# Expert (MoE) phase: routing steps moved by a slot, first gate spread moved later, and weight splitting reordered and started earlier

A Trainium2 kernel in raw Bass, reviewed for correctness before it was run.

## The reference

~~~python
import numpy as np
import jax
import jax.numpy as jnp
def _softmax(x, axis=-1):
    return jax.nn.softmax(x, axis=axis)
def _gelu(x):
    return jax.nn.gelu(x, approximate=True)
def _silu(x):
    return jax.nn.silu(x)
def _sigmoid(x):
    return jax.nn.sigmoid(x)
def _layernorm(x, axis=-1, eps=1e-05):
    m = jnp.mean(x, axis=axis, keepdims=True)
    v = jnp.var(x, axis=axis, keepdims=True)
    return (x - m) / jnp.sqrt(v + eps)
def _scatter_add(tgt, idx, src, axis=0):
    return tgt.at[idx].add(src)
def _segment_sum(src, seg, n):
    return jax.ops.segment_sum(src, seg, n)
kernel_name = 'mk_seq_preln_d1_jaxref_r8_f3d498'
def setup_inputs(seed: int=0):
    np.random.seed(seed)
    _w = jnp.asarray
    def _L0_attn_setup():
        import jax, jax.numpy as jnp
        import numpy as np
        DIM_IN, DIM_K, DIM_V, N_QUERY = (128, 128, 128, 8)
        def _kaiming_uniform(key, shape):
            fan_in = shape[-2] if len(shape) > 1 else shape[-1]
            gain = 1.0 / np.sqrt(3.0)
            bound = gain * np.sqrt(3.0 / fan_in)
            return jax.random.uniform(key, shape, jnp.float32, -bound, bound)
        key = jax.random.key(seed)
        kx, kq, kk, kv, ko = jax.random.split(key, 5)
        x = jax.random.normal(kx, (4, 256, DIM_IN), dtype=jnp.float32)
        proj_q = _kaiming_uniform(kq, (N_QUERY, DIM_IN, DIM_K))
        proj_k = _kaiming_uniform(kk, (DIM_IN, DIM_K))
        proj_v = _kaiming_uniform(kv, (DIM_IN, DIM_V))
        proj_o = _kaiming_uniform(ko, (N_QUERY, DIM_IN, DIM_V))
        return {'x': x, 'proj_q': proj_q, 'proj_k': proj_k, 'proj_v': proj_v, 'proj_o': proj_o}
    _L0_attn_in = _L0_attn_setup()
    def _L0_ffn_setup():
        import jax, jax.numpy as jnp
        import numpy as np
        EMBED = 128
        D_FF = 4 * EMBED
        N_EXPERTS = 8
        TOP_K = 2
        B, S = (2, 128)
        key = jax.random.key(seed)
        ks = jax.random.split(key, 10)
        sc_d = 1.0 / np.sqrt(EMBED)
        sc_h = 1.0 / np.sqrt(D_FF)
        return {'inputs': jax.random.normal(ks[0], (B, S, EMBED), jnp.float32), 'rw1': jax.random.normal(ks[1], (EMBED, D_FF), jnp.float32) * sc_d, 'rb1': jnp.zeros((D_FF,), jnp.float32), 'rw2': jax.random.normal(ks[2], (D_FF, N_EXPERTS), jnp.float32) * sc_h, 'rb2': jnp.zeros((N_EXPERTS,), jnp.float32), 'W1': jax.random.normal(ks[3], (N_EXPERTS, EMBED, D_FF), jnp.float32) * sc_d, 'b1': jnp.zeros((N_EXPERTS, D_FF), jnp.float32), 'W2': jax.random.normal(ks[4], (N_EXPERTS, D_FF, EMBED), jnp.float32) * sc_h, 'b2': jnp.zeros((N_EXPERTS, EMBED), jnp.float32)}
    _L0_ffn_in = _L0_ffn_setup()
    _d = {'L0_attn_x': _L0_attn_in['x'], 'L0_attn_proj_q': _L0_attn_in['proj_q'], 'L0_attn_proj_k': _L0_attn_in['proj_k'], 'L0_attn_proj_v': _L0_attn_in['proj_v'], 'L0_attn_proj_o': _L0_attn_in['proj_o'], 'L0_ffn_rw1': _L0_ffn_in['rw1'], 'L0_ffn_rb1': _L0_ffn_in['rb1'], 'L0_ffn_rw2': _L0_ffn_in['rw2'], 'L0_ffn_rb2': _L0_ffn_in['rb2'], 'L0_ffn_W1': _L0_ffn_in['W1'], 'L0_ffn_b1': _L0_ffn_in['b1'], 'L0_ffn_W2': _L0_ffn_in['W2'], 'L0_ffn_b2': _L0_ffn_in['b2']}
    _x0 = _d['L0_attn_x']
    _d['L0_attn_x'] = jax.random.normal(jax.random.fold_in(jax.random.key(seed), 1), (2, 2048, 128), dtype=_x0.dtype)
    del _x0
    return _d
def reference(L0_attn_x, L0_attn_proj_q, L0_attn_proj_k, L0_attn_proj_v, L0_attn_proj_o, L0_ffn_rw1, L0_ffn_rb1, L0_ffn_rw2, L0_ffn_rb2, L0_ffn_W1, L0_ffn_b1, L0_ffn_W2, L0_ffn_b2):
    def _L0_attn_ref(x, proj_q, proj_k, proj_v, proj_o):
        import jax, jax.numpy as jnp
        import numpy as np
        DIM_IN, DIM_K, DIM_V, N_QUERY = (128, 128, 128, 8)
        def _kaiming_uniform(key, shape):
            fan_in = shape[-2] if len(shape) > 1 else shape[-1]
            gain = 1.0 / np.sqrt(3.0)
            bound = gain * np.sqrt(3.0 / fan_in)
            return jax.random.uniform(key, shape, jnp.float32, -bound, bound)
        Q = jnp.einsum('bnd,hdk->bhnk', x, proj_q)
        K = jnp.einsum('bmd,dk->bmk', x, proj_k)
        V = jnp.einsum('bmd,dv->bmv', x, proj_v)
        logits = jnp.einsum('bhnk,bmk->bhnm', Q, K)
        weights = jax.nn.softmax(logits, axis=-1)
        O = jnp.einsum('bhnm,bmv->bhnv', weights, V)
        Y = jnp.einsum('bhnv,hdv->bnd', O, proj_o)
        return Y
    def _L0_ffn_ref(inputs, rw1, rb1, rw2, rb2, W1, b1, W2, b2):
        import jax, jax.numpy as jnp
        import numpy as np
        EMBED = 128
        D_FF = 4 * EMBED
        N_EXPERTS = 8
        TOP_K = 2
        B, S = (2, 128)
        Bb, Ss, D = inputs.shape
        T = Bb * Ss
        xf = inputs.reshape(T, D)
        score = jax.nn.relu(xf @ rw1 + rb1) @ rw2 + rb2
        _, topi = jax.lax.top_k(score, TOP_K)
        mask = jnp.zeros(score.shape, bool).at[jnp.arange(T)[:, None], topi].set(True)
        gate = jax.nn.softmax(jnp.where(mask, score, -jnp.inf), axis=-1)
        out = jnp.zeros_like(xf)
        for e in range(N_EXPERTS):
            h = jax.nn.relu(xf @ W1[e] + b1[e])
            y = h @ W2[e] + b2[e]
            out = out + gate[:, e:e + 1] * y
        return out.reshape(Bb, Ss, D)
    x = L0_attn_x
    x = x + _L0_attn_ref(_layernorm(x, axis=-1), L0_attn_proj_q, L0_attn_proj_k, L0_attn_proj_v, L0_attn_proj_o)
    x = x + _L0_ffn_ref(_layernorm(x, axis=-1), L0_ffn_rw1, L0_ffn_rb1, L0_ffn_rw2, L0_ffn_rb2, L0_ffn_W1, L0_ffn_b1, L0_ffn_W2, L0_ffn_b2)
    return x
_drawn_inputs = setup_inputs
def setup_inputs(seed=0):
    import zlib
    import numpy as np
    out = dict(_drawn_inputs(seed))
    spreads = {'L0_ffn_rb1': (0.0, 0.1),
     'L0_ffn_rb2': (0.0, 0.1),
     'L0_ffn_b1': (0.0, 0.1),
     'L0_ffn_b2': (0.0, 0.1)}
    factors = {}
    for name, (base, spread) in spreads.items():
        noise = np.random.default_rng([zlib.crc32(name.encode()), seed]).standard_normal(out[name].shape)
        drawn = base * np.exp(spread * noise) if base else spread * noise
        out[name] = jnp.asarray(drawn.astype(out[name].dtype))
    for name, factor in factors.items():
        out[name] = (out[name] * factor).astype(out[name].dtype)
    return out
~~~

## The kernel before

This version passed the check below.

Parts that the change does not touch are left out, as marked.

~~~python
import numpy as np
B, N, D = 2, 2048, 128
HEADS = 8
P = 128
EPS = 1e-5
FF = 512
EXPERTS = 8
CH = 512
TPC = CH // P
TPB = N // P
CPB = N // CH
GPB = CPB * HEADS
TILES = B * TPB
CHUNKS = B * CPB
FT = FF // P
HI, LO = 0, 1
NB = (EXPERTS + 1) * FT
GR = 64
def attention(nc, t, rt):
    import concourse.bass as bass
    from concourse import mybir
    from contextlib import ExitStack
    f32, f32r = mybir.dt.float32, mybir.dt.float32r
    ALU, ACT, AX = mybir.AluOpType, mybir.ActivationFunctionType, mybir.AxisListType
    ds = bass.ds
    x_sb, ident = t["x_sb"], t["ident"]
    SP = 96
    YW = D + 2
    AHEAD = 3
    PV_LAG = 3
    AT_COPY, AT_O, AT_Y, AT_G, AT_MAX = 4, 3, 6, 10, 14
    PREP = 5
    AT_XT = ((4, 13), (3, 1), (3, 13), (2, 1))
    AT_VHI = ((4, 11), (4, 15), (3, 3), (3, 7))
    AT_VLO = ((3, 8), (2, 8), (1, 2), (1, 8))
    AT_WO, AT_M, AT_FIRST_VLO = 1, 6, (None, 5, 9, 11)
    AT_RT_BN, AT_RT_NORM, AT_RT_RW = (2, 0), (2, 10), (2, 8)
    AT_RT_XT, AT_RT_R, AT_RT_S, AT_RT_ST = (1, 0), ((1, 3), (1, 4), (1, 5), (1, 6)), (1, 8), (1, 10)
    AT_RT_G = (1, 11)
    AT_NORM = 5
    with ExitStack() as ctx:
        def sb(name, shape, dt=f32):
            return ctx.enter_context(nc.sbuf_tensor(name, shape, dt))
        def pb(name, shape):
            return ctx.enter_context(nc.psum_tensor(name, shape, f32))
        def sem(name):
            return ctx.enter_context(nc.semaphore(name))
# ... lines 48 to 114 left out
        def _(sp):
# ... lines 116 to 128 left out
            for row in (0, GR // 2):
                sp.dma_start(t["b2_raw"][row:row + EXPERTS, :], t["b2"]).then_inc(s_ffn, 16)
            sp.dma_start(t["w1_raw"][:, :, :], t["W1"].rearrange("e d f -> d e f")).then_inc(s_ffn, 16)
            sp.wait_ge(s_ffn, 8 * 16)
        @block.gpsimd
# ... lines 134 to 186 left out
        def _(act):
# ... lines 188 to 246 left out
            def phase(G, p, first=False, following=True, queries=True, prep=0, togo=0):
                q = 1 - p
                for s in range(TPB):
# ... lines 250 to 252 left out
                    if s == AT_COPY and following:
                        copy_q_hi(G + 1, q)
                    if s == AT_G and queries:
                        new_queries_hi(G + 2, p)
                    if s == AT_MAX and following:
# ... lines 258 to 266 left out
                    for c in range(CPB):
                        if prep and (togo, s) == AT_VHI[c]:
                            val_hi(prep, c)
                        if prep and (togo, s - 1) == AT_XT[c]:
                            xt_hi(prep, c)
            xt_hi(0, 0)
# ... lines 273 to 294 left out
        def _(dve):
            def low(out, x, hi):
                return dve.tensor_tensor(out, x, hi.bitcast(f32), ALU.subtract)
            dve.wait_ge(s_pick, 1)
            dve.memset(m_hl[SP:SP + 1, HI, :, D:D + 1].bitcast(f32), 1.0).then_inc(s_pick, 1)
# ... lines 300 to 361 left out
            def add_eps(b):
                dve.wait_ge(s_mv, b + 1)
                dve.tensor_scalar(mv[:, :, 1], mv[:, :, 1], EPS, None, ALU.add).then_inc(s_ve, 1)
            def normalise(b, n):
                dve.wait_ge(s_rstd, b + 1)
                last = dve.tensor_scalar(xn[:, n, :], x_sb[:, b * TPB + n, :],
# ... lines 368 to 381 left out
            def prepare(b, togo, s):
# ... lines 383 to 389 left out
                if 0 <= n < TPB:
                    normalise(b, n)
                if n > 0 and n % TPC == 0 and n <= TPB:
                    set_one(b, n // TPC - 1)
                for c in range(CPB):
                    if (togo, s) == AT_VLO[c]:
                        val_lo(b, c)
                    if (togo, s - 2) == AT_XT[c]:
                        key_lo(b, c)
            steps = routing_vector(dve, rt, x_sb)
            def route(togo, s):
# ... lines 401 to 403 left out
                if togo == AT_RT_NORM[0] and 0 <= s - AT_RT_NORM[1] < TPC:
                    steps.normalise(0, s - AT_RT_NORM[1])
                if before == AT_RT_RW:
                    dve.wait_ge(rt.s_rwhi, 1)
# ... lines 408 to 416 left out
            def phase(G, p, tile0, first=False, following=True, queries=True, prep=0, togo=0):
                q = 1 - p
                for s in range(TPB):
# ... lines 420 to 434 left out
                    if s == AT_Y and not first:
                        y_add(G - 1, tile0)
                    if s == AT_G and queries:
                        new_queries_lo(G + 2, p)
                    if first and s == AT_WO + 2:
# ... lines 440 to 457 left out
            for c in range(CPB):
                for n in range(c * TPC, (c + 1) * TPC):
                    normalise(0, n)
                set_one(0, c)
                if c == 1:
# ... lines 463 to 498 left out
        def _(pe):
# ... lines 500 to 593 left out
            def phase(batches, G, p, head, col, first=False, following=True, queries_=True,
# ... lines 595 to 597 left out
                for s in range(TPB):
# ... lines 599 to 614 left out
                    for c in range(CPB):
                        if prep and (togo, s) == AT_XT[c]:
                            if s > AT_G:
                                pe.wait_ge(s_nlo, G + 3)
                            else:
# ... lines 620 to 625 left out
                    if s == AT_Y and not first:
# ... lines 627 to 630 left out
                        project(G - 1, head)
                    if s == AT_G and queries_:
                        if first:
                            pe.wait_ge(s_mlo, 1)
# ... lines 635 to 687 left out
def routing_store(nc, ctx):
# ... lines 689 to 691 left out
    def sb(name, shape, dt=f32):
        return ctx.enter_context(nc.sbuf_tensor(name, shape, dt))
    def sem(name):
        return ctx.enter_context(nc.semaphore(name))
# ... lines 696 to 715 left out
    rt.mask = sb("mask", [P, TPC, EXPERTS])
    rt.shifted = sb("shifted", [P, TPC, EXPERTS])
    rt.e8 = sb("e8", [P, TPC, EXPERTS])
    rt.em = sb("em", [P, TPC, EXPERTS])
    rt.gsum = sb("gsum", [P, TPC])
    rt.grcp = sb("grcp", [P, TPC])
    rt.gpad = sb("gpad", [P, TPC, P])
    rt.gT = sb("gT", [GR, 2, CH], f32r)
    rt.s_pad, rt.s_io, rt.s_pass = sem("gpad_cleared"), sem("iota_ready"), sem("passed2")
    rt.s_bt, rt.s_bias = sem("bias_transposed"), sem("bias_ready")
    rt.s_rwhi, rt.s_rwlo = sem("rw1_hi"), sem("rw1_lo")
    rt.s_bn, rt.s_mv, rt.s_ve = sem("bn_stats2"), sem("mean_var2"), sem("var_eps2")
    rt.s_rstd, rt.s_xn = sem("rstd_ready2"), sem("xn_ready2")
    rt.s_xt, rt.s_xhi, rt.s_xlo = sem("x_transposed"), sem("chunk_hi"), sem("chunk_lo")
    rt.s_r, rt.s_rh = sem("router_z"), sem("router_h")
    rt.s_s, rt.s_sT, rt.s_st = sem("router_scores"), sem("sT_ready"), sem("scores_transposed")
    rt.s_s8, rt.s_top = sem("scores_ready"), sem("top_ready")
    rt.s_idx, rt.s_idf = sem("idx_ready"), sem("idxf_ready")
    rt.s_eq, rt.s_mask, rt.s_sh = sem("equal_ready"), sem("mask_ready"), sem("shifted_ready")
    rt.s_e8, rt.s_em, rt.s_gs = sem("gate_exp"), sem("gate_masked"), sem("gate_sum")
    rt.s_gr, rt.s_g = sem("gate_rcp"), sem("gates_ready")
    rt.s_gt, rt.s_ghi, rt.s_glo = sem("gates_transposed"), sem("gT_hi"), sem("gT_lo")
    return rt
def routing_gpsimd(pool, rt, mhalf):
    from concourse import mybir
    def power(C):
        pool.wait_ge(rt.s_ve, C + 1)
        pool.tensor_tensor(rt.rstd[:, :], rt.mv[:, :, 1], mhalf[:, 0:TPC],
                           mybir.AluOpType.pow).then_inc(rt.s_rstd, 1)
    return power
def routing_scalar(act, rt):
    from concourse import mybir
    ACT = mybir.ActivationFunctionType
    steps = Store()
    def x_hi(C, q):
        act.wait_ge(rt.s_xt, C + 1)
        act.activation(rt.xT_hl[:, q, HI, :], rt.mb[:, 0, :], ACT.Copy).then_inc(rt.s_xhi, 1)
    def router_h(C, f):
        act.wait_ge(rt.s_r, C * FT + f + 1)
        act.activation(rt.rh[:, f, :], rt.mb[:, f % 2, :], ACT.Relu,
                       bias=rt.biasT[:, EXPERTS * FT + f:EXPERTS * FT + f + 1]).then_inc(rt.s_rh, 1)
    def score(C):
        act.wait_ge(rt.s_s, C + 1)
        act.activation(rt.sT[:, :], rt.mb[0:EXPERTS, 0, :], ACT.Copy).then_inc(rt.s_sT, 1)
    def gate_exp(C):
        act.wait_ge(rt.s_sh, C + 1)
        act.activation(rt.e8[:, :, :], rt.shifted[:, :, :], ACT.Exp).then_inc(rt.s_e8, 1)
    def gate_hi(C, q):
        act.wait_ge(rt.s_gt, C + 1)
        act.activation(rt.gT[:, q, :], rt.mb[0:GR, 1, :], ACT.Copy).then_inc(rt.s_ghi, 1)
    steps.x_hi = x_hi
    steps.router_h = router_h
    steps.score = score
    steps.gate_exp = gate_exp
    steps.gate_hi = gate_hi
    return steps
def routing_vector(dve, rt, x_sb):
    import concourse.bass as bass
    from concourse import mybir
    f32 = mybir.dt.float32
    ALU, AX = mybir.AluOpType, mybir.AxisListType
    ds = bass.ds
    steps = Store()
    def low(out, x, hi, done):
        dve.tensor_tensor(out, x, hi.bitcast(f32), ALU.subtract).then_inc(done, 1)
    def tile(C, u):
        return x_sb[:, ds(C * TPC + u, 1), :].rearrange("p a d -> p (a d)")
    def moments(C, step):
        if step == 0:
            for u in range(TPC):
                last = dve.bn_stats(rt.bn[:, u, :], tile(C, u))
            last.then_inc(rt.s_bn, 1)
        if step == 1:
            dve.wait_ge(rt.s_bn, C + 1)
            dve.sem_inc(rt.s_pass, 1)
            for u in range(TPC):
                last = dve.bn_aggr(rt.mv[:, u, :], rt.bn[:, u, :])
            last.then_inc(rt.s_mv, 1)
        if step == 2:
            dve.wait_ge(rt.s_mv, C + 1)
            dve.tensor_scalar(rt.mv[:, :, 1], rt.mv[:, :, 1], EPS, None, ALU.add).then_inc(rt.s_ve, 1)
    def normalise(C, u):
        if u == 0:
            dve.wait_ge(rt.s_rstd, C + 1)
        dve.tensor_scalar(rt.xn[:, u * D:(u + 1) * D], tile(C, u), rt.mv[:, u, 0:1],
                          rt.rstd[:, u:u + 1], ALU.subtract, ALU.mult).then_inc(rt.s_xn, 1)
    def x_lo(C, q):
        dve.wait_ge(rt.s_xhi, C + 1)
        low(rt.xT_hl[:, q, LO, :], rt.mb[:, 0, :], rt.xT_hl[:, q, HI, :], rt.s_xlo)
    def over(a):
        return a.to_broadcast([P, TPC, EXPERTS])
    def gates(C, step):
        if step == 0:
            dve.wait_ge(rt.s_st, C + 1)
            dve.tensor_tensor(rt.s8[:, :, :], rt.mb[:, 1, 0:TPC * EXPERTS]
                              .rearrange("p (u e) -> p u e", u=TPC),
                              rt.rb2[:, :].rearrange("p (a e) -> p a e", a=1)
                              .to_broadcast([P, TPC, EXPERTS]), ALU.add).then_inc(rt.s_s8, 1)
        if step == 1:
            dve.wait_ge(rt.s_s8, C + 1)
            dve.sem_inc(rt.s_pass, 1)
            for u in range(TPC):
                last = dve.max(rt.top[:, u, :], rt.s8[:, u, :])
            last.then_inc(rt.s_top, 1)
        if step == 2:
            dve.wait_ge(rt.s_top, C + 1)
            dve.tensor_tensor(rt.shifted[:, :, :], rt.s8[:, :, :], over(rt.top[:, :, 0:1]),
                              ALU.subtract).then_inc(rt.s_sh, 1)
            for u in range(TPC):
                last = dve.max_index(rt.idx[:, u, :], rt.top[:, u, :], rt.s8[:, u, :])
            last.then_inc(rt.s_idx, 1)
        if step == 3:
            dve.wait_ge(rt.s_idx, C + 1)
            dve.tensor_copy(rt.idxf[:, :, :], rt.idx[:, :, :]).then_inc(rt.s_idf, 1)
        if step == 4:
            dve.wait_ge(rt.s_idf, C + 1)
            dve.tensor_tensor(rt.is0[:, :, :], rt.iota[:, :, :], over(rt.idxf[:, :, 0:1]), ALU.is_equal)
            dve.tensor_tensor(rt.is1[:, :, :], rt.iota[:, :, :], over(rt.idxf[:, :, 1:2]),
                              ALU.is_equal).then_inc(rt.s_eq, 1)
        if step == 5:
            dve.wait_ge(rt.s_eq, C + 1)
            dve.tensor_tensor(rt.mask[:, :, :], rt.is0[:, :, :], rt.is1[:, :, :],
                              ALU.add).then_inc(rt.s_mask, 1)
        if step == 6:
            dve.wait_ge(rt.s_e8, C + 1)
            dve.wait_ge(rt.s_mask, C + 1)
            dve.tensor_tensor(rt.em[:, :, :], rt.e8[:, :, :], rt.mask[:, :, :], ALU.mult).then_inc(rt.s_em, 1)
        if step == 7:
            dve.wait_ge(rt.s_em, C + 1)
            dve.tensor_reduce(rt.gsum[:, :], rt.em[:, :, :], AX.X, ALU.add).then_inc(rt.s_gs, 1)
        if step == 8:
            dve.wait_ge(rt.s_gs, C + 1)
            dve.reciprocal(rt.grcp[:, :], rt.gsum[:, :]).then_inc(rt.s_gr, 1)
        if step == 9:
            dve.wait_ge(rt.s_gr, C + 1)
            r = rt.grcp[:, :].rearrange("p (u a) -> p u a", a=1)
            dve.tensor_tensor(rt.gpad[:, :, 0:EXPERTS], rt.em[:, :, :], over(r), ALU.mult)
            dve.tensor_tensor(rt.gpad[:, :, 32:32 + EXPERTS], rt.em[:, :, :], over(r),
                              ALU.mult).then_inc(rt.s_g, 1)
    def gate_lo(C, q):
        dve.wait_ge(rt.s_ghi, C + 1)
        rows = slice(32, 32 + EXPERTS)
        low(rt.gT[rows, q, :], rt.mb[rows, 1, :], rt.gT[rows, q, :], rt.s_glo)
    steps.moments = moments
    steps.normalise = normalise
    steps.x_lo = x_lo
    steps.gates = gates
    steps.gate_lo = gate_lo
    return steps
def routing_tensor(pe, rt, ident):
    steps = Store()
    def product(out, lhs, rhs, start, stop):
        pe.matmul(out, lhs(HI), rhs(HI), start=start, stop=False)
        pe.matmul(out, lhs(HI), rhs(LO), start=False, stop=False)
        return pe.matmul(out, lhs(LO), rhs(HI), start=False, stop=stop)
    def x_transposes(C):
        pe.wait_ge(rt.s_xn, (C + 1) * TPC)
        for u in range(TPC):
            last = pe.transpose(rt.mb[:, 0, u * P:(u + 1) * P], rt.xn[:, u * D:(u + 1) * D], ident[:, :])
        last.then_inc(rt.s_xt, 1)
    def router(C, q, f):
        if f == 0:
            pe.wait_ge(rt.s_xlo, C + 1)
        if f >= 2:
            pe.wait_ge(rt.s_rh, C * FT + f - 1)
        product(rt.mb[:, f % 2, :], lambda a: rt.rw1_hl[:, a, f * P:(f + 1) * P],
                lambda a: rt.xT_hl[:, q, a, :], True, True).then_inc(rt.s_r, 1)
    def score(C):
        pe.wait_ge(rt.s_rh, (C + 1) * FT)
        for f in range(FT):
            last = pe.matmul(rt.mb[0:EXPERTS, 0, :], rt.rw2[:, f, :], rt.rh[:, f, :],
                             start=f == 0, stop=f == FT - 1)
        last.then_inc(rt.s_s, 1)
    def score_transposes(C):
        pe.wait_ge(rt.s_sT, C + 1)
        pe.sem_inc(rt.s_pass, 1)
        for u in range(TPC):
            last = pe.transpose(rt.mb[:, 1, u * EXPERTS:(u + 1) * EXPERTS],
                                rt.sT[:, u * P:(u + 1) * P], ident[0:EXPERTS, 0:EXPERTS])
        last.then_inc(rt.s_st, 1)
    def gate_transposes(C):
        pe.wait_ge(rt.s_g, C + 1)
        for u in range(TPC):
            last = pe.transpose(rt.mb[:, 1, u * P:(u + 1) * P], rt.gpad[:, u, :], ident[:, :])
        last.then_inc(rt.s_gt, 1)
    steps.x_transposes = x_transposes
    steps.router = router
    steps.score = score
    steps.score_transposes = score_transposes
    steps.gate_transposes = gate_transposes
    return steps
def experts(nc, t, rt):
    import concourse.bass as bass
    from concourse import mybir
    from contextlib import ExitStack
    f32, f32r, u32 = mybir.dt.float32, mybir.dt.float32r, mybir.dt.uint32
    ALU, ACT, AX = mybir.AluOpType, mybir.ActivationFunctionType, mybir.AxisListType
    ds = bass.ds
    x_sb, ident = t["x_sb"], t["ident"]
    w1_raw, b2_raw = t["w1_raw"], t["b2_raw"]
    SLOTS = EXPERTS * FT
    LAG = 5
    RING = 8
    AT_XT, AT_R, AT_S, AT_ST, AT_G, AT_GT = 10, (12, 13, 15, 16), 18, 20, 21, 28
    with ExitStack() as ctx:
        def sb(name, shape, dt=f32):
            return ctx.enter_context(nc.sbuf_tensor(name, shape, dt))
        def pb(name, shape):
            return ctx.enter_context(nc.psum_tensor(name, shape, f32))
        def sem(name):
            return ctx.enter_context(nc.semaphore(name))
        w1_hl = sb("w1_hl", [P, 2, EXPERTS, FF], f32r)
        w2_hl = sb("w2_hl", [P, 2, EXPERTS, FF], f32r)
        b2_hl = sb("b2_hl", [GR, 2, D], f32r)
        w2_raw = sb("w2_raw", [P, EXPERTS, FF])
        mhalf = sb("mhalf2", [P, TPC])
        rt.xn = sb("xn2", [P, CH])
        rt.sT = sb("sT", [EXPERTS, CH])
        biasT, xT_hl, gT, sel = rt.biasT, rt.xT_hl, rt.gT, rt.sel
        gbc = sb("gbc", [P, 2, CH])
        tt = sb("tt", [P, 4, CH])
        h_hl = sb("h_hl", [P, RING, 2, CH], f32r)
        y_sb = sb("y_sb", [P, CH])
        zb = pb("zb", [P, 4, CH])
        yb = pb("yb", [P, CH])
        gb = pb("gb", [P, CH])
        rt.mb = mb = pb("mb", [P, 2, CH])
        s_mh, s_w2a, s_w2b = sem("mhalf_ready2"), sem("w2_first_loaded"), sem("w2_loaded")
        s_b2hi, s_b2lo = sem("b2_hi"), sem("b2_lo")
        s_w1hi, s_w1lo, s_w2hi, s_w2lo = sem("w1_hi"), sem("w1_lo"), sem("w2_hi"), sem("w2_lo")
        s_gb, s_gbc = sem("gate_spread"), sem("gbc_ready")
        s_z, s_tt, s_hhi, s_hlo, s_w2 = (sem(n) for n in (
            "z_done", "tt_ready", "h_hi", "h_lo", "second_done"))
        s_y, s_ysb, s_yt, s_yadd = sem("y_chunk"), sem("y_in_sbuf"), sem("y_transposed"), sem("y_added2")
        s_out = sem("out_stored")
        block = ctx.enter_context(nc.Block())
        @block.sync
        def _(sp):
            w2 = w2_raw[:, :, :].rearrange("p e (f d) -> p (e f) d", f=FT)
            src = t["W2"].rearrange("e (f p) d -> p (e f) d", p=P)
            sp.dma_start(w2[:, 0:FT, :], src[:, 0:FT, :]).then_inc(s_w2a, 16)
            sp.dma_start(w2[:, FT:, :], src[:, FT:, :]).then_inc(s_w2b, 16)
            out = t["out"].rearrange("b n d -> (b n) d")
            with sp.Fori(0, CHUNKS) as c:
                sp.wait_ge(s_yadd, c + 1)
                sp.dma_start(out[ds(c * CH, CH), :].rearrange("(u p) d -> p u d", p=P),
                             x_sb[:, ds(c * TPC, TPC), :]).then_inc(s_out, 16)
            sp.wait_ge(s_out, 16 * CHUNKS)
        @block.gpsimd
        def _(pool):
            pool.memset(mhalf[:, :], -0.5).then_inc(s_mh, 1)
            pool.wait_ge(s_mh, 1)
            power = routing_gpsimd(pool, rt, mhalf)
            for e in range(1, EXPERTS + 1):
                for raw, hl, hi, lo, expert in ((w2_raw, w2_hl, s_w2hi, s_w2lo, e - 1),
                                                (w1_raw, w1_hl, s_w1hi, s_w1lo, e)):
                    if expert < EXPERTS:
                        pool.wait_ge(hi, expert + 1)
                        pool.tensor_tensor(hl[:, LO, expert, :], raw[:, expert, :],
                                           hl[:, HI, expert, :].bitcast(f32),
                                           ALU.subtract).then_inc(lo, 1)
                if e == 2:
                    power(1)
            with pool.Fori(2, CHUNKS) as c:
                power(c)
        @block.scalar
        def _(act):
            steps = routing_scalar(act, rt)
            def gate_copy(C, e):
                act.wait_ge(s_gb, C * EXPERTS + e + 1)
                act.activation(gbc[:, e % 2, :], gb[:, :], ACT.Copy).then_inc(s_gbc, 1)
            def w1_hi(e):
                act.activation(w1_hl[:, HI, e, :], w1_raw[:, e, :], ACT.Copy).then_inc(s_w1hi, 1)
            def w2_hi(e):
                act.wait_ge(s_w2a if e == 0 else s_w2b, 16)
                act.activation(w2_hl[:, HI, e, :], w2_raw[:, e, :], ACT.Copy).then_inc(s_w2hi, 1)
            w1_hi(0)
            gate_copy(0, 0)
            act.activation(b2_hl[:, HI, :], b2_raw[:, :], ACT.Copy).then_inc(s_b2hi, 1)
            def phase(C, p, prep=True, first=False):
                q = 1 - p
                for k in range(SLOTS):
                    act.wait_ge(s_tt, C * SLOTS + k + 1)
                    if not (first and k < RING):
                        act.wait_ge(s_w2, C * SLOTS + k - RING + 1)
                    act.activation(h_hl[:, k % RING, HI, :], tt[:, k % 4, :], ACT.Relu).then_inc(s_hhi, 1)
                    if first and k % FT == 0:
                        w2_hi(k // FT)
                        if k // FT + 1 < EXPERTS:
                            w1_hi(k // FT + 1)
                    if k % FT == 1 and k + FT < SLOTS:
                        gate_copy(C, k // FT + 1)
                    if k == 2 and not first:
                        act.wait_ge(s_y, C)
                        act.activation(y_sb[:, :], yb[:, :], ACT.Copy).then_inc(s_ysb, 1)
                    if prep:
                        if k == AT_XT:
                            steps.x_hi(C + 1, q)
                        for f in range(FT):
                            if k == AT_R[f]:
                                steps.router_h(C + 1, f)
                        if k == AT_S:
                            steps.score(C + 1)
                        if k == AT_G + 1:
                            steps.gate_exp(C + 1)
                        if k == AT_GT:
                            steps.gate_hi(C + 1, q)
                        if k == SLOTS - 2:
                            gate_copy(C + 1, 0)
            phase(0, 0, first=True)
            with act.Fori(0, (CHUNKS - 2) // 2) as i:
                phase(i * 2 + 1, 1)
                phase(i * 2 + 2, 0)
            phase(CHUNKS - 1, 1, prep=False)
            act.wait_ge(s_y, CHUNKS)
            act.activation(y_sb[:, :], yb[:, :], ACT.Copy).then_inc(s_ysb, 1)
        @block.vector
        def _(dve):
            def low(out, x, hi, done):
                dve.tensor_tensor(out, x, hi.bitcast(f32), ALU.subtract).then_inc(done, 1)
            steps = routing_vector(dve, rt, x_sb)
            dve.wait_ge(s_w1hi, 1)
            low(w1_hl[:, LO, 0, :], w1_raw[:, 0, :], w1_hl[:, HI, 0, :], s_w1lo)
            dve.wait_ge(s_b2hi, 1)
            low(b2_hl[:, LO, :], b2_raw[:, :], b2_hl[:, HI, :], s_b2lo)
            def scale(C, k):
                if k % FT == 0:
                    dve.wait_ge(s_gbc, C * EXPERTS + k // FT + 1)
                dve.wait_ge(s_z, C * SLOTS + k + 1)
                dve.scalar_tensor_tensor(tt[:, k % 4, :], zb[:, k % 4, :], biasT[:, k:k + 1],
                                         gbc[:, k // FT % 2, :], ALU.add, ALU.mult).then_inc(s_tt, 1)
            def hidden_lo(C, k):
                dve.wait_ge(s_hhi, C * SLOTS + k + 1)
                dve.scalar_tensor_tensor(h_hl[:, k % RING, LO, :], tt[:, k % 4, :], 0.0,
                                         h_hl[:, k % RING, HI, :].bitcast(f32), ALU.max,
                                         ALU.subtract).then_inc(s_hlo, 1)
            def add_y(C):
                dve.wait_ge(s_yt, C + 1)
                tok = x_sb[:, ds(C * TPC, TPC), :].rearrange("p u d -> p (u d)")
                dve.tensor_tensor(tok, mb[:, 1, :], tok, ALU.add).then_inc(s_yadd, 1)
            def phase(C, p, prep=True, first=False):
                q = 1 - p
                for k in range(SLOTS):
                    scale(C, k)
                    step = 2 * (k - AT_G)
                    if prep and 0 <= step < 10:
                        steps.gates(C + 1, step)
                    if k > 0:
                        hidden_lo(C, k - 1)
                    elif not first:
                        hidden_lo(C - 1, SLOTS - 1)
                    if k == LAG + 1 and not first:
                        add_y(C - 1)
                    if prep:
                        if k < 3:
                            steps.moments(C + 1, k)
                        if 4 <= k < 4 + TPC:
                            steps.normalise(C + 1, k - 4)
                        if k == AT_XT:
                            steps.x_lo(C + 1, q)
                        if 0 <= step < 10:
                            steps.gates(C + 1, step + 1)
                        if k == AT_GT:
                            steps.gate_lo(C + 1, q)
            phase(0, 0, first=True)
            with dve.Fori(0, (CHUNKS - 2) // 2) as i:
                phase(i * 2 + 1, 1)
                phase(i * 2 + 2, 0)
            phase(CHUNKS - 1, 1, prep=False)
            hidden_lo(CHUNKS - 1, SLOTS - 1)
            add_y(CHUNKS - 1)
        @block.tensor
        def _(pe):
            def product(out, lhs, rhs, start, stop):
                pe.matmul(out, lhs(HI), rhs(HI), start=start, stop=False)
                pe.matmul(out, lhs(HI), rhs(LO), start=False, stop=False)
                return pe.matmul(out, lhs(LO), rhs(HI), start=False, stop=stop)
            steps = routing_tensor(pe, rt, ident)
            def spread(C, p, e):
                if e == 0:
                    pe.wait_ge(rt.s_glo, C + 1)
                else:
                    pe.wait_ge(s_gbc, C * EXPERTS + e)
                pe.matmul(gb[:, :], sel[:, e, :], gT[:, p, :], start=True, stop=True).then_inc(s_gb, 1)
            def first_product(C, p, k, first):
                if k % FT == 0 and first:
                    pe.wait_ge(s_w1lo, k // FT + 1)
                if not (first and k < 4):
                    pe.wait_ge(s_tt, C * SLOTS + k - 3)
                product(zb[:, k % 4, :], lambda a: w1_hl[:, a, k // FT, k % FT * P:(k % FT + 1) * P],
                        lambda a: xT_hl[:, p, a, :], True, True).then_inc(s_z, 1)
            def second_product(C, k, first):
                if k % FT == 0 and first:
                    pe.wait_ge(s_w2lo, k // FT + 1)
                if k == 0 and not first:
                    pe.wait_ge(s_ysb, C)
                pe.wait_ge(s_hlo, C * SLOTS + k + 1)
                product(yb[:, :], lambda a: w2_hl[:, a, k // FT, k % FT * D:(k % FT + 1) * D],
                        lambda a: h_hl[:, k % RING, a, :], k == 0, False).then_inc(s_w2, 1)
            def finish(C, p):
                pe.matmul(yb[:, :], b2_hl[:, HI, :], gT[:, p, :], start=False, stop=False)
                pe.matmul(yb[:, :], b2_hl[:, LO, :], gT[:, p, :], start=False, stop=True).then_inc(s_y, 1)
            def y_transposes(C):
                pe.wait_ge(s_ysb, C + 1)
                for u in range(TPC):
                    last = pe.transpose(mb[:, 1, u * P:(u + 1) * P], y_sb[:, u * P:(u + 1) * P], ident[:, :])
                last.then_inc(s_yt, 1)
            def phase(C, p, prep=True, first=False):
                q = 1 - p
                for k in range(SLOTS):
                    first_product(C, p, k, first)
                    if k % FT == 1 and k + FT < SLOTS:
                        spread(C, p, k // FT + 1)
                    if k >= LAG:
                        second_product(C, k - LAG, first)
                    elif not first:
                        second_product(C - 1, SLOTS - LAG + k, False)
                        if k == LAG - 1:
                            finish(C - 1, q)
                    if k == LAG + 1 and not first:
                        y_transposes(C - 1)
                    if prep:
                        if k == AT_XT:
                            steps.x_transposes(C + 1)
                        for f in range(FT):
                            if k == AT_R[f]:
                                if f == 1 and not first:
                                    pe.wait_ge(s_yadd, C)
                                steps.router(C + 1, q, f)
                        if k == AT_S:
                            steps.score(C + 1)
                        if k == AT_ST:
                            steps.score_transposes(C + 1)
                        if k == AT_GT:
                            steps.gate_transposes(C + 1)
                        if k == SLOTS - 2:
                            spread(C + 1, q, 0)
            spread(0, 0, 0)
            phase(0, 0, first=True)
            pe.wait_ge(s_w2lo, EXPERTS)
            pe.wait_ge(s_b2lo, 1)
            with pe.Fori(0, (CHUNKS - 2) // 2) as i:
                phase(i * 2 + 1, 1)
                phase(i * 2 + 2, 0)
            phase(CHUNKS - 1, 1, prep=False)
            for k in range(SLOTS - LAG, SLOTS):
                second_product(CHUNKS - 1, k, False)
            finish(CHUNKS - 1, 1)
            y_transposes(CHUNKS - 1)
def build(nc, t):
    from concourse import mybir
    from contextlib import ExitStack
    f32 = mybir.dt.float32
    with ExitStack() as ctx:
        t["x_sb"] = ctx.enter_context(nc.sbuf_tensor("x_sb", [P, TILES, D], f32))
        t["ident"] = ctx.enter_context(nc.sbuf_tensor("ident", [P, P], f32))
        t["w1_raw"] = ctx.enter_context(nc.sbuf_tensor("w1_raw", [P, EXPERTS, FF], f32))
        t["b2_raw"] = ctx.enter_context(nc.sbuf_tensor("b2_raw", [GR, D], f32))
        rt = routing_store(nc, ctx)
        attention(nc, t, rt)
        experts(nc, t, rt)
_INS = {"L0_attn_x": "x", "L0_attn_proj_q": "wq", "L0_attn_proj_k": "wk", "L0_attn_proj_v": "wv",
        "L0_attn_proj_o": "wo", "L0_ffn_rw1": "rw1", "L0_ffn_rb1": "rb1", "L0_ffn_rw2": "rw2",
        "L0_ffn_rb2": "rb2", "L0_ffn_W1": "W1", "L0_ffn_b1": "b1", "L0_ffn_W2": "W2", "L0_ffn_b2": "b2"}
def kernel(**inputs):
    import concourse.bacc as bacc
    from concourse import mybir
    from concourse.bass_utils import run_bass_kernel_spmd as run
    nc = bacc.Bacc("TRN2", target_bir_lowering=False, num_devices=1)
    arrays, t = {}, {}
    for name, short in _INS.items():
        a = np.ascontiguousarray(inputs[name])
        arrays[name] = a
        t[short] = nc.dram_tensor(name, a.shape, mybir.dt.from_np(a.dtype), kind="ExternalInput").ap()
    t["out"] = nc.dram_tensor("out", (B, N, D), mybir.dt.float32, kind="ExternalOutput").ap()
    build(nc, t)
    return run(nc, [arrays], core_ids=[0]).results[0]["out"]
~~~

## The change

The change retunes the software pipeline of the expert phase. The first trip splits the `W1` weights further ahead: ScalarE rounds experts 1 and 2 before the slot loop, and GpSimd takes each `W1` remainder before the `W2` one, so the first products wait less. Routing for the next chunk normalises from slot 3 and transposes at slot 9. The spread and copy of the next chunk's first gate move to the last slot, where the gates have had more time to arrive.

~~~diff
--- before.py
+++ after.py
@@ -915,9 +915,9 @@
     w1_raw, b2_raw = t["w1_raw"], t["b2_raw"]
     SLOTS = EXPERTS * FT
     LAG = 5
     RING = 8
-    AT_XT, AT_R, AT_S, AT_ST, AT_G, AT_GT = 10, (12, 13, 15, 16), 18, 20, 21, 28
+    AT_XT, AT_R, AT_S, AT_ST, AT_G, AT_GT = 9, (12, 13, 15, 16), 18, 20, 21, 28
     with ExitStack() as ctx:
         def sb(name, shape, dt=f32):
             return ctx.enter_context(nc.sbuf_tensor(name, shape, dt))
         def pb(name, shape):
@@ -966,10 +966,10 @@
             pool.memset(mhalf[:, :], -0.5).then_inc(s_mh, 1)
             pool.wait_ge(s_mh, 1)
             power = routing_gpsimd(pool, rt, mhalf)
             for e in range(1, EXPERTS + 1):
-                for raw, hl, hi, lo, expert in ((w2_raw, w2_hl, s_w2hi, s_w2lo, e - 1),
-                                                (w1_raw, w1_hl, s_w1hi, s_w1lo, e)):
+                for raw, hl, hi, lo, expert in ((w1_raw, w1_hl, s_w1hi, s_w1lo, e),
+                                                (w2_raw, w2_hl, s_w2hi, s_w2lo, e - 1)):
                     if expert < EXPERTS:
                         pool.wait_ge(hi, expert + 1)
                         pool.tensor_tensor(hl[:, LO, expert, :], raw[:, expert, :],
                                            hl[:, HI, expert, :].bitcast(f32),
@@ -990,8 +990,10 @@
                 act.wait_ge(s_w2a if e == 0 else s_w2b, 16)
                 act.activation(w2_hl[:, HI, e, :], w2_raw[:, e, :], ACT.Copy).then_inc(s_w2hi, 1)
             w1_hi(0)
             gate_copy(0, 0)
+            w1_hi(1)
+            w1_hi(2)
             act.activation(b2_hl[:, HI, :], b2_raw[:, :], ACT.Copy).then_inc(s_b2hi, 1)
             def phase(C, p, prep=True, first=False):
                 q = 1 - p
                 for k in range(SLOTS):
@@ -1000,10 +1002,10 @@
                         act.wait_ge(s_w2, C * SLOTS + k - RING + 1)
                     act.activation(h_hl[:, k % RING, HI, :], tt[:, k % 4, :], ACT.Relu).then_inc(s_hhi, 1)
                     if first and k % FT == 0:
                         w2_hi(k // FT)
-                        if k // FT + 1 < EXPERTS:
-                            w1_hi(k // FT + 1)
+                        if k // FT + 3 < EXPERTS:
+                            w1_hi(k // FT + 3)
                     if k % FT == 1 and k + FT < SLOTS:
                         gate_copy(C, k // FT + 1)
                     if k == 2 and not first:
                         act.wait_ge(s_y, C)
@@ -1019,9 +1021,9 @@
                         if k == AT_G + 1:
                             steps.gate_exp(C + 1)
                         if k == AT_GT:
                             steps.gate_hi(C + 1, q)
-                        if k == SLOTS - 2:
+                        if k == SLOTS - 1:
                             gate_copy(C + 1, 0)
             phase(0, 0, first=True)
             with act.Fori(0, (CHUNKS - 2) // 2) as i:
                 phase(i * 2 + 1, 1)
@@ -1068,10 +1070,10 @@
                         add_y(C - 1)
                     if prep:
                         if k < 3:
                             steps.moments(C + 1, k)
-                        if 4 <= k < 4 + TPC:
-                            steps.normalise(C + 1, k - 4)
+                        if 3 <= k < 3 + TPC:
+                            steps.normalise(C + 1, k - 3)
                         if k == AT_XT:
                             steps.x_lo(C + 1, q)
                         if 0 <= step < 10:
                             steps.gates(C + 1, step + 1)
@@ -1147,9 +1149,9 @@
                         if k == AT_ST:
                             steps.score_transposes(C + 1)
                         if k == AT_GT:
                             steps.gate_transposes(C + 1)
-                        if k == SLOTS - 2:
+                        if k == SLOTS - 1:
                             spread(C + 1, q, 0)
             spread(0, 0, 0)
             phase(0, 0, first=True)
             pe.wait_ge(s_w2lo, EXPERTS)
~~~

## The check

The check is the build for the chip, then a run in the instruction-level simulator with its race detector on. The run must end, and the outputs must be finite and agree with the reference within bounds. The ways it can end:

A. it passes
B. a data race: two accesses to the same memory (SBUF, PSUM or DRAM) that nothing orders, a PSUM bank conflict among them
C. a semaphore race: a wait that different increments can meet, or an increment or clear that is not ordered with a wait and can change what the wait sees
D. deadlock or hang: instructions wait on each other for ever, whether the build finds the cycle, the simulator stops, or the run times out
E. NaN or inf turns up in an output or on the way
F. wrong values: finite, but they differ from the reference by more than the check allows
G. a read of memory that was never written or still holds another tile's data, or an access out of bounds
H. the build refuses the kernel: no space, an operand or instruction that the hardware rules do not allow, or a check of the builder such as low-precision accumulation
I. the chip stops the program with an error

## The review, before the run

**Steady-state moves**

- Gate spread at `k == SLOTS - 1`: `spread(C+1, q, 0)` overwrites `gb` after waiting only on `s_glo`. DVE emits `gate_lo` at slot 28, after `scale(C, 28)`, which waits for `s_gbc >= C*8+8`. The last `gate_copy` has therefore read `gb`. Safe.
- `gate_copy(C+1, 0)` writes `gbc[:, 0]`. Its last readers are slots 24..27, and ScalarE has waited for `s_tt >= C*32+32`. Safe. PE and ScalarE moved together, so the `s_gb` and `s_gbc` counts still match.
- `AT_XT = 9`: all three engines use the constant, and `normalise` at 3..6 ends earlier. `x_transposes` writes `mb[:, 0]`, while `y_transposes` uses `mb[:, 1]`. Router f=1 at slot 13 still waits for `s_yadd`. Safe.
- `rt.xn` rewritten from slot 3: the previous transposes are ordered through `s_xt`, `s_xhi` and the earlier `x_lo`. Safe.
- `w1_hi` runs as 0, 1, 2, then `k // FT + 3` up to 7. That is eight increments in expert order, matching `pool.wait_ge(hi, expert + 1)`.
- Shapes, dtypes and numerics are unchanged.

**First trip: the wait for rstd**

This place deserves the least trust. At slot 3 of `phase(0, 0, first=True)`, DVE now runs `normalise(1, 0)`. That begins with `dve.wait_ge(rt.s_rstd, C + 1)`, here `s_rstd >= 2`. Chunk 0 in the attention block accounts for the first increment, and the second is `power(1)`.

GpSimd issues `power(1)` only under `if e == 2`, after both splits of that trip. The second split is now `w2` expert 1, which waits for `s_w2hi >= 2`. ScalarE gives that increment in `w2_hi(1)` at `k == 4`, behind `act.wait_ge(s_tt, C * SLOTS + k + 1)`, which is `s_tt >= 5`.

The fifth `s_tt` is DVE's `scale(0, 4)`, which follows slot 3 in DVE program order. The cycle is:

1. DVE in slot 3 waits for `s_rstd >= 2`, with `s_tt` at 4.
2. GpSimd waits for `s_w2hi >= 2`, with it at 1, before `power(1)`.
3. ScalarE at slot 4 waits for `s_tt >= 5`.

PE cannot break it. It gets through slot 7, whose `s_tt >= 4` is met, then stops at slot 8 on `s_tt >= 5`.

The old code had no slot of slack. `normalise` started at slot 4, after `scale(0, 4)` in the same loop body, so ScalarE could issue `w2_hi(1)` and `w1_hi(2)`. Bringing `w1_hi(2)` forward does not help, because `w2_hi(1)` remains at slot 4. Later phases are safe because `power(c)` then depends only on `s_ve`. This is the unsatisfiable set of waits that the Trainium skill's "Debugging Trainium Hangs" lists first among causes.

**Second suspicion: `s_w1lo`**

DVE increments it for expert 0 and GpSimd for experts 1..7. PE's first wait is `s_w1lo >= 1`. Previously GpSimd's first `w1` split came after `w2` expert 0, hence after `s_tt >= 1`, hence after DVE's split.

Now it needs only `s_w1hi >= 2`, which ScalarE reaches without any dependence on DVE's split. Either increment could meet PE's wait, and PE could then read `w1_hl[:, LO, 0, :]` early.

In likely timing DVE goes first: GpSimd's split starts two ScalarE activations later. Values would then be right, but the ordering is missing. A detector that judges a late increment against an already-met wait could report this before the stall. The stall itself does not depend on timing.

**Chances**

A 2%, B 3%, C 38%, D 54%, E 0%, F 1%, G 1%, H 1%, I 0%.

Forecast: D

## The result

The version failed with a semaphore race.

~~~text
SemaphoreRace: Pool (I-7098) increments semaphore 199:w1_lo from 1 to 2 and is not ordered after PE (I-8886)'s wait for it >= 1, which can be met by DVE (I-7901) (incremented it to 1) and also by this update: on hardware the wait may pass after either.
~~~

## The repair

A later version passed the same check. Against the failing version:

~~~diff
--- before.py
+++ after.py
@@ -935,18 +935,19 @@
         gbc = sb("gbc", [P, 2, CH])
         tt = sb("tt", [P, 4, CH])
         h_hl = sb("h_hl", [P, RING, 2, CH], f32r)
         y_sb = sb("y_sb", [P, CH])
         zb = pb("zb", [P, 4, CH])
         yb = pb("yb", [P, CH])
         gb = pb("gb", [P, CH])
         rt.mb = mb = pb("mb", [P, 2, CH])
         s_mh, s_w2a, s_w2b = sem("mhalf_ready2"), sem("w2_first_loaded"), sem("w2_loaded")
+        s_w1f = sem("w1_first_lo")
         s_b2hi, s_b2lo = sem("b2_hi"), sem("b2_lo")
         s_w1hi, s_w1lo, s_w2hi, s_w2lo = sem("w1_hi"), sem("w1_lo"), sem("w2_hi"), sem("w2_lo")
         s_gb, s_gbc = sem("gate_spread"), sem("gbc_ready")
         s_z, s_tt, s_hhi, s_hlo, s_w2 = (sem(n) for n in (
             "z_done", "tt_ready", "h_hi", "h_lo", "second_done"))
         s_y, s_ysb, s_yt, s_yadd = sem("y_chunk"), sem("y_in_sbuf"), sem("y_transposed"), sem("y_added2")
         s_out = sem("out_stored")
         block = ctx.enter_context(nc.Block())
         @block.sync
@@ -968,19 +969,19 @@
             power = routing_gpsimd(pool, rt, mhalf)
             for e in range(1, EXPERTS + 1):
                 for raw, hl, hi, lo, expert in ((w1_raw, w1_hl, s_w1hi, s_w1lo, e),
                                                 (w2_raw, w2_hl, s_w2hi, s_w2lo, e - 1)):
                     if expert < EXPERTS:
                         pool.wait_ge(hi, expert + 1)
                         pool.tensor_tensor(hl[:, LO, expert, :], raw[:, expert, :],
                                            hl[:, HI, expert, :].bitcast(f32),
                                            ALU.subtract).then_inc(lo, 1)
-                if e == 2:
+                if e == 1:
                     power(1)
             with pool.Fori(2, CHUNKS) as c:
                 power(c)
         @block.scalar
         def _(act):
             steps = routing_scalar(act, rt)
             def gate_copy(C, e):
                 act.wait_ge(s_gb, C * EXPERTS + e + 1)
                 act.activation(gbc[:, e % 2, :], gb[:, :], ACT.Copy).then_inc(s_gbc, 1)
@@ -1031,19 +1032,19 @@
             phase(CHUNKS - 1, 1, prep=False)
             act.wait_ge(s_y, CHUNKS)
             act.activation(y_sb[:, :], yb[:, :], ACT.Copy).then_inc(s_ysb, 1)
         @block.vector
         def _(dve):
             def low(out, x, hi, done):
                 dve.tensor_tensor(out, x, hi.bitcast(f32), ALU.subtract).then_inc(done, 1)
             steps = routing_vector(dve, rt, x_sb)
             dve.wait_ge(s_w1hi, 1)
-            low(w1_hl[:, LO, 0, :], w1_raw[:, 0, :], w1_hl[:, HI, 0, :], s_w1lo)
+            low(w1_hl[:, LO, 0, :], w1_raw[:, 0, :], w1_hl[:, HI, 0, :], s_w1f)
             dve.wait_ge(s_b2hi, 1)
             low(b2_hl[:, LO, :], b2_raw[:, :], b2_hl[:, HI, :], s_b2lo)
             def scale(C, k):
                 if k % FT == 0:
                     dve.wait_ge(s_gbc, C * EXPERTS + k // FT + 1)
                 dve.wait_ge(s_z, C * SLOTS + k + 1)
                 dve.scalar_tensor_tensor(tt[:, k % 4, :], zb[:, k % 4, :], biasT[:, k:k + 1],
                                          gbc[:, k // FT % 2, :], ALU.add, ALU.mult).then_inc(s_tt, 1)
             def hidden_lo(C, k):
@@ -1095,19 +1096,22 @@
             steps = routing_tensor(pe, rt, ident)
             def spread(C, p, e):
                 if e == 0:
                     pe.wait_ge(rt.s_glo, C + 1)
                 else:
                     pe.wait_ge(s_gbc, C * EXPERTS + e)
                 pe.matmul(gb[:, :], sel[:, e, :], gT[:, p, :], start=True, stop=True).then_inc(s_gb, 1)
             def first_product(C, p, k, first):
                 if k % FT == 0 and first:
-                    pe.wait_ge(s_w1lo, k // FT + 1)
+                    if k == 0:
+                        pe.wait_ge(s_w1f, 1)
+                    else:
+                        pe.wait_ge(s_w1lo, k // FT)
                 if not (first and k < 4):
                     pe.wait_ge(s_tt, C * SLOTS + k - 3)
                 product(zb[:, k % 4, :], lambda a: w1_hl[:, a, k // FT, k % FT * P:(k % FT + 1) * P],
                         lambda a: xT_hl[:, p, a, :], True, True).then_inc(s_z, 1)
             def second_product(C, k, first):
                 if k % FT == 0 and first:
                     pe.wait_ge(s_w2lo, k // FT + 1)
                 if k == 0 and not first:
                     pe.wait_ge(s_ysb, C)
~~~

## Which parts matter

Each of these was run through the same check:

- only the part of the repair at lines 944 to 944 (from `s_b2hi, s_b2lo = sem("b2_hi"), sem("b2_lo")`) of the failing version: failed with a semaphore race, as before
- only the part of the repair at lines 977 to 977 (from `if e == 2:`) of the failing version: failed with a semaphore race, as before
- the repair without its part at lines 977 to 977 (from `if e == 2:`) of the failing version: deadlocked ("DeadlockException: Deadlock detected! / simulate(): machine quiescent with 45 timeline(s) still parked — deadlock: /   core 0 I-10408: parked on SemWait { wait: SyncWait { sync_type: semaphore, id: 213, ant_name: Some("y_added2"), wait_mode: sem_ge_reg, wait_value: None, wait_reg: Some("SP_tmp_7072") }, receive_overhead_ns: 0 }")
- the repair without its part at lines 1040 to 1040 (from `low(w1_hl[:, LO, 0, :], w1_raw[:, 0, :], w1_hl[:, HI, 0, :], s_w1lo)`) of the failing version: deadlocked ("DeadlockException: Deadlock detected! / simulate(): machine quiescent with 62 timeline(s) still parked — deadlock: /   core 0 I-10408: parked on SemWait { wait: SyncWait { sync_type: semaphore, id: 213, ant_name: Some("y_added2"), wait_mode: sem_ge_reg, wait_value: None, wait_reg: Some("SP_tmp_7072") }, receive_overhead_ns: 0 }")
- the repair without its part at lines 1104 to 1104 (from `pe.wait_ge(s_w1lo, k // FT + 1)`) of the failing version: failed with a data race ("RaceCondition: Single-core race (core 0) / READ(w1_hl) without proper synchronization with prior op WRITE(w1_hl) which is DVE instruction #2799, but this READ is only synchronized with DVE instructions through #2798. / Prior Instruction I-7901 : DVE TensorTensor wait:S[w1_hi]>=1 out=[dt.float32r@w1_hl_set+4096:[[8192, 128], [1, 512]]] in=[dt.float32@w1_raw_set:[[4096, 128], [1, 512]], dt.float32@w1_hl_set:[[8192, 128], [1, 512]]] op=AluOpType.subtract  update:S[w1_first_lo]++1")

## Why

**The fault.** `s_w1lo` has two incrementers. DVE counts expert 0 with `low(w1_hl[:, LO, 0, :], w1_raw[:, 0, :], w1_hl[:, HI, 0, :], s_w1lo)`. GpSimd counts experts 1 to 7 through `.then_inc(lo, 1)`. PE's first wait, `pe.wait_ge(s_w1lo, k // FT + 1)` at k = 0, asks for 1 and means DVE's increment.

Before the change a chain ordered GpSimd's first increment after that wait:

1. PE passes the wait, forms slot 0's product and increments `s_z`.
2. DVE's `scale(0, 0)` waits for `s_z`, then increments `s_tt`.
3. ScalarE waits for `s_tt >= 1`, and only then issues `w2_hi(0)` and `w1_hi(1)`.
4. GpSimd splits `w2` expert 0, then `w1` expert 1, and increments `s_w1lo`.

The change cut the chain in two places. ScalarE issues `w1_hi(1)` before the slot loop, behind only `w1_hi(0)`, which waits for nothing, and `gate_copy(0, 0)`, which needs `spread(0, 0, 0)`. PE issues that spread before its wait. GpSimd takes `w1` expert 1 before `w2` expert 0, so from the other engines it needs only `s_w1hi >= 2`. By the code either edit alone would leave the increment behind `s_tt >= 1`; that is not run.

In the simulated run DVE took the count to 1 and GpSimd to 2. Nothing ordered GpSimd's update after PE's wait for 1, so either could meet it. That is the message.

**The repair.** DVE now increments a new semaphore, `s_w1f`. PE waits `pe.wait_ge(s_w1f, 1)` at k = 0 and `pe.wait_ge(s_w1lo, k // FT)` afterwards. Each count then has one incrementer, and PE's first wait can be met only by the split it needs. This is a cure.

The partial runs show that the pieces belong together:

- The declaration alone fails as before.
- Without the DVE line, nothing increments `s_w1f`, and the run deadlocks.
- Without the PE lines, PE's wait for `s_w1lo >= 1` is met by GpSimd alone. The tool then reports an unsynchronised READ of `w1_hl` against DVE's write, which is the harm behind the original message.

**The line `if e == 1:`.** It has nothing to do with the semaphore race: alone, it fails as before. It removes a second fault, since the repair without it deadlocks. In code order the cycle is:

- DVE increments `s_tt` four times (slots 0 to 3). It then reaches `normalise(1, 0)` in slot 3 and waits for `s_rstd >= 2`.
- GpSimd, at e = 2, waits for `s_w2hi >= 2` before `power(1)`.
- ScalarE, at k = 4, waits for `s_tt >= 5` before `w2_hi(1)`.

With `power(1)` at e = 1, GpSimd needs from the slot loop only `w2_hi(0)` of slot 0 and `s_ve`, which DVE gives at slot 2.

**Not settled.** The printed deadlock lines name only the store, parked on `y_added2`. The cycle is read from the code. GpSimd's early increment needs nothing from the slot loop, which accounts for the race being reported before the stall.

## On a chip

Yes, by the code: the missing order lets PE's first wait pass on GpSimd's increment and read `w1_hl[:, LO, 0, :]` before DVE has written it, giving wrong products, though nothing shown says how often the timing would fall that way. The stall behind it does not depend on timing, and the Trainium skill's "Debugging Trainium Hangs" lists an unsatisfiable set of waits among the causes of hangs, so this version would be expected to hang on a chip; no chip run is shown.

## The review in hindsight

The review named the cause that was reported and chose another letter. Under "Second suspicion" it identified both incrementers, the lost chain through `s_tt >= 1`, and that "Either increment could meet PE's wait". It gave that 38% and forecast the deadlock at 54%.

The step that went wrong was the weighing. "The stall itself does not depend on timing" is true, but certainty that a stall exists does not make it the first failure. The review raised the order of the two events and did not work it out, although the code allows it.

GpSimd's increment for expert 1 needs from the other engines only `s_w1hi >= 2`, given before ScalarE's slot loop. DVE's stall comes in slot 3, after four scaled products. The unordered increment is therefore expected first. The review also treated the detector's rule as doubtful ("could report this before the stall"). Its remark "In likely timing DVE goes first" agrees with the message, and it rightly added that "the ordering is missing", which is what a race detector asks about.

The deadlock analysis was sound as a second fault: the repair without `if e == 1:` deadlocked.

## What to carry to other kernels

When work is issued earlier, list every semaphore that more than one engine increments, and for each wait ask what keeps the other engine's increment behind it. Such an order may exist only through a long chain of other waits, which a reorder can cut; one semaphore per incrementing engine, as in the repair, lets each wait name the engine it means, and the count in every wait must then be checked again. When two faults are found, place both events in code order before deciding which shows first, and expect the second to remain once the first is repaired. When a consumer is moved one slot earlier, recount what its producer must wait for, down to the slot.
